# A change to a kernel

A Trainium2 kernel in Tile for eight cores. Each change is traced through the code before it is run; then its result is given, and at the end why.

## The inputs

From the reference program:

~~~python
kernel_name = 'mk_prb_d1_jaxref_r4_e2b38f'
~~~

The reference program's inputs, by name, type and shape, before any split over the cores:

~~~text
L0_attn_hidden_states: bfloat16 [2, 4096, 512]
L0_attn_Wq: bfloat16 [512, 512]
L0_attn_Wk: bfloat16 [512, 512]
L0_attn_Wv: bfloat16 [512, 512]
L0_attn_Wb: bfloat16 [512, 16]
L0_attn_o_norm_weight: bfloat16 [32]
L0_attn_Wo: bfloat16 [512, 512]
L0_ffn_gate_w: bfloat16 [512, 1536]
L0_ffn_up_w: bfloat16 [512, 1536]
L0_ffn_down_w: bfloat16 [1536, 512]
L0_ffn_gate_scale: bfloat16 [1536]
L0_ffn_up_scale: bfloat16 [1536]
L0_ffn_down_scale: bfloat16 [512]
~~~

## The kernel

This version passes the check below.

~~~python
from concourse import mybir
import concourse.bass as bass
from concourse.masks import make_identity
from concourse.kernels.custom_comms.mesh import tile_mesh_allgather_device
from concourse.kernels.custom_comms.operand import get_peer_info
from concourse.libnrt import PhysicalAddress, logical_to_physical_core_id
BF = mybir.dt.bfloat16
F32 = mybir.dt.float32
I32 = mybir.dt.int32
I16 = mybir.dt.int16
ALU = mybir.AluOpType
ACTF = mybir.ActivationFunctionType
AX = mybir.AxisListType
MESH = ("core_a", "core_b", "hbm")
GROUPS = [list(range(8))]
def input_shard_spec():
    return {
        "L0_attn_hidden_states": (None, MESH, None),
        "L0_ffn_gate_w": (None, MESH),
        "L0_ffn_up_w": (None, MESH),
        "L0_ffn_down_w": (None, MESH),
        "L0_ffn_down_scale": (MESH,),
    }
def bc(ap, axis, n):
    a = ap.unsqueeze(axis)
    shape = list(a.shape)
    shape[axis] = n
    return a.to_broadcast(shape)
def rsqrt(nc, pool, x, n, tag):
    v = nc.vector
    y = pool.tile([128, n], F32, name=f"{tag}_y", tag="rs_y", bufs=2)
    t = pool.tile([128, n], F32, name=f"{tag}_t", tag="rs_t", bufs=1)
    h = pool.tile([128, n], F32, name=f"{tag}_h", tag="rs_h", bufs=1)
    v.tensor_single_scalar(out=t[:].bitcast(I32), in_=x[:].bitcast(I32), scalar=1, op=ALU.logical_shift_right)
    v.tensor_scalar(out=y[:].bitcast(I32), in0=t[:].bitcast(I32), scalar1=-1.0, scalar2=float(0x5F3759DF), op0=ALU.mult, op1=ALU.add)
    v.tensor_scalar(out=h[:], in0=x[:], scalar1=-0.5, scalar2=None, op0=ALU.mult)
    for _ in range(2):
        v.tensor_tensor(out=t[:], in0=y[:], in1=y[:], op=ALU.mult)
        v.tensor_tensor(out=t[:], in0=t[:], in1=h[:], op=ALU.mult)
        v.scalar_tensor_tensor(out=y[:], in0=t[:], scalar=1.5, in1=y[:], op0=ALU.add, op1=ALU.mult)
    return y
def kernel(tc, ins, outs):
    nc = tc.nc
    out = outs[0]
    pid = nc.vector.partition_id()
    x_in = ins["L0_attn_hidden_states"]
    PE = nc.tensor
    E = mybir.EngineType
    Q = [slice(32 * q, 32 * q + 32) for q in range(4)]
    H = [slice(0, 64), slice(64, 128)]
    ds_d = nc.dram_tensor("ffn_ds", [98304], BF)
    df_d = nc.dram_tensor("ffn_df", [8 * 98304], BF)
    land = [nc.dram_tensor(f"land{t}", [8, 128, 512], BF) for t in range(8)]
    const = tc.sbuf_pool(name="const", bufs=1)
    sm = tc.sbuf_pool(name="small", bufs=2)
    work = tc.sbuf_pool(name="work", bufs=3)
    big = tc.sbuf_pool(name="bigp", bufs=1)
    ppb = tc.psum_pool(name="ppb", bufs=2)
    pps = tc.psum_pool(name="pps", bufs=3)
    with const as const, sm as sm, work as work, big as big, ppb as ppb, pps as pps:
        def t4(name):
            return big.tile([128, 2048], BF, name=name, tag="t4", bufs=9)
        def nt(name):
            return big.tile([128, 4096], BF, name=name, tag="nt", bufs=4)
        def w1(name):
            return work.tile([128, 1024], BF, name=name, tag="w1", bufs=5)
        def psum2(name):
            return pps.tile([128, 2, 512], F32, name=name, tag="ps")
        turn = [0]
        def evac(out, in_):
            turn[0] += 1
            if turn[0] % 2 == 0:
                nc.vector.tensor_copy(out, in_)
            else:
                nc.scalar.copy(out, in_)
        xe = nt("xe")
        xs = [xe[:, t * 512:t * 512 + 512] for t in range(8)]
        for t in range(8):
            nc.sync.dma_start(out=xs[t], in_=x_in[t // 4, (t % 4) * 128:(t % 4) * 128 + 128, :])
        Wkq = nt("wkq")
        Wv_ = t4("wv")
        W = {"k": Wkq[:, 0:2048], "q": Wkq[:, 2048:4096], "v": Wv_[:]}
        wb = const.tile([128, 4, 16], BF, name="wb")
        for nm in ("k", "q", "v"):
            nc.sync.dma_start(out=W[nm].rearrange("p (k n) -> p k n", k=4),
                              in_=ins["L0_attn_W" + nm].rearrange("(k p) n -> p k n", p=128))
            if nm == "k":
                nc.sync.dma_start(out=wb[:], in_=ins["L0_attn_Wb"].rearrange("(k p) n -> p k n", p=128))
        gsh = t4("gsh")
        ush = t4("ush")
        dsh = t4("dsh")
        dsc = sm.tile([128, 64], BF, name="dsc", bufs=1)
        with nc.allow_non_contiguous_dma(reason="column shards"):
            nc.gpsimd.dma_start(out=gsh[:, 0:768].rearrange("p (k n) -> p k n", k=4),
                                in_=ins["L0_ffn_gate_w"].rearrange("(k p) n -> p k n", p=128))
            nc.gpsimd.dma_start(out=ush[:, 0:768].rearrange("p (k n) -> p k n", k=4),
                                in_=ins["L0_ffn_up_w"].rearrange("(k p) n -> p k n", p=128))
            nc.gpsimd.dma_start(out=dsh[:, 0:768].rearrange("p (k n) -> p k n", k=12),
                                in_=ins["L0_ffn_down_w"].rearrange("(k p) n -> p k n", p=128))
            nc.gpsimd.dma_start(out=dsc[:], in_=ins["L0_ffn_down_scale"][:].partition_broadcast(128))
        ident = const.tile([128, 128], BF, name="ident")
        make_identity(nc, ident[:])
        i32t = const.tile([128, 32], BF, name="i32t")
        i64t = const.tile([128, 64], BF, name="i64t")
        mlow = const.tile([128, 64], BF, name="mlow")
        mupp = const.tile([128, 64], BF, name="mupp")
        minc = const.tile([128, 64], BF, name="minc")
        for q in range(4):
            nc.vector.tensor_copy(i32t[Q[q], :], ident[Q[q], Q[q]])
        for c in range(2):
            nc.vector.tensor_copy(i64t[H[c], :], ident[H[c], H[c]])
        for t, val, cmp, step, mult in ((mlow, -1.0, ALU.is_gt, -1, 1), (mupp, -1.0, ALU.is_gt, 1, -1), (minc, 1.0, ALU.is_ge, 1, -1)):
            nc.gpsimd.memset(t[:], val)
            for c in range(2):
                nc.gpsimd.affine_select(out=t[H[c], :], in_=t[H[c], :], compare_op=cmp, fill=0.0, base=0,
                                        pattern=[[step, 64]], channel_multiplier=mult)
        ind = const.tile([128, 4], BF, name="ind")
        ind32 = const.tile([128, 4], BF, name="ind32")
        nc.vector.memset(ind[:], 0.0)
        nc.vector.memset(ind32[:], 0.0)
        for q in range(4):
            nc.vector.memset(ind[Q[q], q:q + 1], 1.0)
            nc.vector.memset(ind32[Q[q], q:q + 1], 1.0 / 32)
        warm = const.tile([128, 512], BF, name="warm")
        nc.vector.memset(warm[:], 0.0)
        nc.scalar.activation(warm[:, 0:1], warm[:, 0:1], ACTF.Silu)
        wps = ppb.tile([128, 512], F32, name="wps", tag="pb")
        for i in range(16):
            PE.matmul(wps[:], warm[:, 0:128], warm[:], start=True, stop=True)
        xnT = const.tile([128, 4, 8, 128], BF, name="xnT")
        for b in range(2):
            mv = sm.tile([128, 4, 2], F32, name="mv")
            for t in range(4):
                st = sm.tile([128, 6], F32, name="st")
                nc.vector.bn_stats(out=st[:], in_=xs[b * 4 + t])
                nc.vector.bn_aggr(out=mv[:, t, :], in_=st[:])
            ve = sm.tile([128, 4], F32, name="ve")
            nc.vector.tensor_scalar(out=ve[:], in0=mv[:, :, 1], scalar1=1e-5, scalar2=None, op0=ALU.add)
            rstd = rsqrt(nc, sm, ve, 4, "ln")
            for t2 in range(2):
                ps = pps.tile([128, 2, 4, 128], BF, name="pT", tag="ps", padded_shape=[128, 2, 8, 128]) if False else pps.tile([128, 2, 1024], BF, name="pT", tag="ps")
                for j in range(2):
                    t = t2 * 2 + j
                    xn = w1("xn")
                    nc.vector.tensor_scalar(out=xn[:, 0:512], in0=xs[b * 4 + t], scalar1=mv[:, t, 0:1], scalar2=rstd[:, t:t + 1],
                                            op0=ALU.subtract, op1=ALU.mult)
                    for k in range(4):
                        PE.transpose(ps[:, j, k * 128:k * 128 + 128], xn[:, k * 128:k * 128 + 128], ident[:])
                    cp = nc.scalar.copy if j else nc.vector.tensor_copy
                    cp(xnT[:, :, b * 4 + t, :], ps[:, j, 0:512].rearrange("p (k n) -> p k n", k=4))
        wg = const.tile([128, 4, 1536], BF, name="wg")
        wu = const.tile([128, 4, 1536], BF, name="wu")
        for sh in (gsh, ush, dsh):
            qm = t4("qm")
            src, e, m = sh[:, 0:768], sh[:, 1024:1792], qm[:].bitcast(F32)[:, 0:768]
            nc.vector.tensor_single_scalar(out=e.bitcast(I16), in_=src.bitcast(I16), scalar=0x7F80, op=ALU.bitwise_and)
            nc.vector.tensor_scalar(out=m, in0=e, scalar1=2.0 ** -6, scalar2=1.5 * 2.0 ** 20, op0=ALU.max, op1=ALU.mult)
            qs_ = t4("qsum")
            s = qs_[:].bitcast(F32)[:, 0:768]
            nc.gpsimd.tensor_tensor(out=s, in0=m, in1=src, op=ALU.add)
            nc.gpsimd.tensor_tensor(out=src, in0=s, in1=m, op=ALU.subtract)
        dv = dsh[:, 0:768].rearrange("p (k n) -> p k n", k=12)
        nc.gpsimd.tensor_tensor(out=dv, in0=dv, in1=bc(dsc[:], 1, 12), op=ALU.mult)
        nc.gpsimd.dma_start(out=ds_d[:].rearrange("(p f) -> p f", p=128), in_=dsh[:, 0:768])
        wg5 = wg[:].rearrange("p k (r n) -> p k r n", r=8)
        wu5 = wu[:].rearrange("p k (r n) -> p k r n", r=8)
        with tc.collective(replica_groups=GROUPS, shared_outs=[wg[:], wu[:], df_d[:]], sems=3) as cc:
            for sem, dst, full, sh, pat in ((cc.sems[0], wg5, wg[:], gsh[:, 0:768].rearrange("p (k n) -> p k n", k=4), "R p k n -> S p k R n"),
                                            (cc.sems[1], wu5, wu[:], ush[:, 0:768].rearrange("p (k n) -> p k n", k=4), "R p k n -> S p k R n"),
                                            (cc.sems[2], df_d[:], df_d[:], ds_d[:], "R c -> S (R c)")):
                inc = cc.remote_dma_broadcast_einops(dst, sh, remote_sem=sem, repeat=pat)
                cc.wait_inc(sem, inc, acquire=[full])
        wo = const.tile([128, 4, 512], BF, name="wo")
        onw = const.tile([128, 1], BF, name="onw")
        onwf = const.tile([128, 1], F32, name="onwf")
        nc.sync.dma_start(out=wo[:], in_=ins["L0_attn_Wo"].rearrange("(k p) n -> p k n", p=128))
        for q in range(4):
            nc.sync.dma_start(out=onw[Q[q], :], in_=ins["L0_attn_o_norm_weight"][:].unsqueeze(1))
        wd = const.tile([128, 8, 12, 64], BF, name="wd")
        nc.sync.dma_start(out=wd[:], in_=df_d[:].rearrange("(r p k n) -> p r k n", r=8, p=128, k=12))
        gsc = const.tile([128, 12], BF, name="gsc")
        usc = const.tile([128, 12], BF, name="usc")
        gscf = const.tile([128, 12], F32, name="gscf")
        uscf = const.tile([128, 12], F32, name="uscf")
        with nc.allow_non_contiguous_dma(reason="per-channel scales"):
            nc.sync.dma_start(out=gsc[:], in_=ins["L0_ffn_gate_scale"].rearrange("(m p) -> p m", p=128))
            nc.sync.dma_start(out=usc[:], in_=ins["L0_ffn_up_scale"].rearrange("(m p) -> p m", p=128))
        nc.gpsimd.tensor_copy(gscf[:], gsc[:])
        nc.gpsimd.tensor_copy(uscf[:], usc[:])
        nc.gpsimd.tensor_copy(onwf[:], onw[:])
        nc.vector.tensor_scalar(out=wo[:], in0=wo[:], scalar1=onwf[:], scalar2=None, op0=ALU.mult)
        fuse0 = const.tile([128, 12, 512], BF, name="fuse0")
        FU = [[fuse0[:, m] for m in range(12)], []]
        def ffn_gate_up(m, b):
            pg = ppb.tile([128, 512], F32, name="pg", tag="pb")
            pu = ppb.tile([128, 512], F32, name="pu", tag="pb")
            for p_, w_ in ((pg, wg), (pu, wu)):
                for k in range(4):
                    PE.matmul(p_[:], w_[:, k, m * 128:m * 128 + 128], xnT[:, k, b * 4:b * 4 + 4, :], start=k == 0, stop=k == 3)
            sg = work.tile([128, 512], BF, name="sg", bufs=2)
            nc.scalar.activation(sg[:], pg[:], ACTF.Silu, scale=gscf[:, m:m + 1])
            nc.vector.scalar_tensor_tensor(out=FU[b][m], in0=pu[:], scalar=uscf[:, m:m + 1], in1=sg[:],
                                           op0=ALU.mult, op1=ALU.mult)
        send = const.tile([128, 2, 4, 64], BF, name="send")
        ST = [{}, {}]
        qe = const.tile([128, 128], F32, name="qeps")
        def proj(b):
            S = ST[b]
            KQ = big.tile([128, 4, 4, 2, 128], BF, name="KQ", tag="kq", bufs=2)
            K4 = big.tile([128, 4, 16, 32], BF, name="K4", tag="k4", bufs=2)
            X = [big.tile([128, 2, 16, 96], BF, name="X", tag="x6", bufs=4) for _ in range(2)]
            S.update(KQ=KQ, K4=K4, X=X)
            pz = ppb.tile([128, 4, 16], F32, name="pz", tag="pb")
            for t in range(4):
                for k in range(4):
                    PE.matmul(pz[:, t, :], xnT[:, k, b * 4 + t, :], wb[:, k, :], start=k == 0, stop=k == 3)
            th = sm.tile([128, 64], F32, name="th")
            nc.scalar.activation(th[:], pz[:].rearrange("p t h -> p (t h)"), ACTF.Tanh, scale=0.5)
            sx = sm.tile([128, 128], F32, name="sx")
            nc.vector.tensor_scalar(out=sx[:, 64:128], in0=th[:], scalar1=0.5, scalar2=0.5, op0=ALU.mult, op1=ALU.add)
            kraw = []
            for t2 in range(2):
                pk = psum2("pk")
                for j in range(2):
                    for k in range(4):
                        PE.matmul(pk[:, j], xnT[:, k, b * 4 + t2 * 2 + j, :], W["k"][:, k * 512:k * 512 + 512], start=k == 0, stop=k == 3)
                ks = w1("ks")
                nc.scalar.activation(ks[:], pk[:].rearrange("p j n -> p (j n)"), ACTF.Square)
                kr = w1("kr")
                nc.scalar.copy(kr[:], pk[:].rearrange("p j n -> p (j n)"))
                nc.vector.tensor_reduce(out=sx[:, t2 * 32:t2 * 32 + 32], in_=ks[:].rearrange("p (h d) -> p h d", d=32), axis=AX.X, op=ALU.add)
                kraw.append(kr)
            nc.vector.tensor_scalar(out=sx[:, 0:64], in0=sx[:, 0:64], scalar1=1e-24, scalar2=None, op0=ALU.max)
            rs = rsqrt(nc, sm, sx, 128, "kb")
            sqb = sm.tile([128, 64], F32, name="sqb")
            ksc = sm.tile([128, 64], F32, name="ksc")
            nc.vector.tensor_tensor(out=sqb[:], in0=sx[:, 64:128], in1=rs[:, 64:128], op=ALU.mult)
            nc.vector.tensor_tensor(out=ksc[:], in0=sqb[:], in1=rs[:, 0:64], op=ALU.mult)
            for t2 in range(2):
                nc.vector.tensor_tensor(out=K4[:, 2 * t2:2 * t2 + 2].rearrange("p t h d -> p (t h) d"), in0=kraw[t2][:].rearrange("p (h d) -> p h d", d=32),
                                        in1=bc(ksc[:, t2 * 32:t2 * 32 + 32], 2, 32), op=ALU.mult)
                nc.gpsimd.tensor_copy(X[t2][:, :, :, 0:32], K4[:, 2 * t2:2 * t2 + 2])
            for g2 in range(2):
                pq = psum2("pq")
                for j in range(2):
                    g = g2 * 2 + j
                    for k in range(4):
                        PE.matmul(pq[:, j], W["q"][:, k * 512 + g * 128:k * 512 + g * 128 + 128], xnT[:, k, b * 4:b * 4 + 4, :], start=k == 0, stop=k == 3)
                    evac(KQ[:, :, g, :, 64:128], pq[:, j].rearrange("p (t c i) -> p t c i", t=4, c=2))
            yield
            for t in range(4):
                ps = ppb.tile([128, 4, 128], BF, name="pT", tag="pb")
                for g in range(4):
                    PE.transpose(ps[:, g, :], K4[:, t, g * 4:g * 4 + 4].rearrange("p h d -> p (h d)"), ident[:])
                evac(KQ[:, t, :, :, 0:64], ps[:].rearrange("p g (c i) -> p g c i", c=2))
            yield
            V = t4("V")
            Vv = V[:].rearrange("p (t h i) -> p t h i", t=4, h=16)
            S["V"] = Vv
            for t2 in range(2):
                pv = psum2("pv")
                for j in range(2):
                    for k in range(4):
                        PE.matmul(pv[:, j], xnT[:, k, b * 4 + t2 * 2 + j, :], W["v"][:, k * 512:k * 512 + 512], start=k == 0, stop=k == 3)
                vr = w1("vr")
                nc.scalar.activation(vr[:], pv[:].rearrange("p j n -> p (j n)"), ACTF.Silu)
                nc.gpsimd.tensor_tensor(out=Vv[:, 2 * t2:2 * t2 + 2].rearrange("p t h d -> p (t h) d"), in0=vr[:].rearrange("p (h d) -> p h d", d=32),
                                        in1=bc(sqb[:, t2 * 32:t2 * 32 + 32], 2, 32), op=ALU.mult)
            yield
            qs = t4("qs")
            qsv = qs[:].rearrange("p (a c i) -> p a c i", a=16, c=2)
            KQa = KQ[:].rearrange("p t g c x -> p (t g) c x")
            nc.gpsimd.tensor_tensor(out=qsv, in0=KQa[:, :, :, 64:128], in1=KQa[:, :, :, 64:128], op=ALU.mult)
            pqs = ppb.tile([128, 16, 4], F32, name="pqs", tag="pb")
            for tg in range(16):
                PE.matmul(pqs[:, tg, :], qs[:, tg * 128:tg * 128 + 128], ind[:], start=True, stop=True)
            nc.vector.tensor_scalar(out=qe[:, b * 64:b * 64 + 64], in0=pqs[:].rearrange("p a q -> p (a q)"), scalar1=1e-24, scalar2=32.0 * 1e-5, op0=ALU.max, op1=ALU.mult)
            ZE = big.tile([128, 9, 4, 64], BF, name="ZE", tag="ZE", bufs=2)
            S["ZE"] = ZE
            nc.gpsimd.memset(ZE[:, 1:9, :, 0:32], 0.0)
            nc.gpsimd.memset(ZE[:, 0, :, 32:64], 0.0)
            nc.gpsimd.tensor_copy(ZE[:, 0, :, 0:32], bc(i32t[:], 1, 4))
            yield
        def op64(lhsT, rhs, out, flip, acc=None):
            for sh in range(2):
                p = psum2("p64")
                if acc is not None:
                    for r in range(2):
                        for c in range(2):
                            PE.matmul(p[H[r], c].rearrange("p (s i) -> p s i", i=64), i64t[H[c], :], acc[H[c], r, sh * 8:sh * 8 + 8], start=True, stop=False)
                for s_ in range(8):
                    for r in range(2):
                        for c in range(2):
                            o = p[H[r], c] if flip else p[H[c], r]
                            PE.matmul(o[:, s_ * 64:s_ * 64 + 64], lhsT[H[c], r, sh * 8 + s_], rhs[H[c], r, sh * 8 + s_],
                                      start=acc is None, stop=acc is None or s_ == 7)
                evac(out[:, :, sh * 8:sh * 8 + 8], p[:].rearrange("p r (s i) -> p r s i", i=64))
        def op128(lhsT, rhs, out):
            for sq in range(4):
                p = psum2("p128")
                pv = p[:].rearrange("p c (s w i) -> p c s w i", s=4, w=2)
                for r in range(2):
                    for c in range(2):
                        PE.matmul(pv[H[r], c, :, 1], i64t[H[c], :], rhs[H[c], r, sq * 4:sq * 4 + 4, 1], start=True, stop=False, skip_group_check=True)
                for s_ in range(4):
                    for r in range(2):
                        for c in range(2):
                            PE.matmul(pv[H[r], c, s_], lhsT[H[c], r, sq * 4 + s_], rhs[H[c], r, sq * 4 + s_], start=False, stop=s_ == 3, skip_group_check=True)
                evac(out[:, :, sq * 4:sq * 4 + 4].rearrange("p r s w i -> p r (s w i)"), p[:])
        def stream(b, th):
            S = ST[b]
            KQ, K4, X, Vv, ZE = S["KQ"], S["K4"], S["X"][th], S["V"], S["ZE"]
            def m4(name):
                return t4(name)[:].rearrange("p (u s i) -> p u s i", u=2, s=16)
            def n8(name):
                return nt(name)[:].rearrange("p (u s w i) -> p u s w i", u=2, s=16, w=2)
            Ar, N0, M0 = m4("Ar"), m4("N0"), m4("M0")
            for u in range(2):
                for t in range(2):
                    p = psum2("pal")
                    pv = p[:].rearrange("p j (g w i) -> p j g w i", g=4, w=2)
                    for g in range(4):
                        for c in range(2):
                            for j in range(2):
                                q = Q[2 * u + j]
                                PE.matmul(pv[H[c], j, g], KQ[q, 2 * th + t, g, c, 0:64], KQ[q, 2 * th + t, g, c, :], start=True, stop=True)
                    av = Ar[:, u].rearrange("p (j t g) i -> p j t g i", j=2, t=2)
                    nc.scalar.copy(av[:, :, t], pv[:, :, :, 0])
                    xv = X[:, t].rearrange("p (g u j) x -> p u j g x", u=2, j=2)
                    xl_ = xv[:, u, :, :, 32:96]
                    nc.scalar.copy(xl_, pv[:, :, :, 1])
                    nc.gpsimd.tensor_tensor(out=xl_, in0=xl_, in1=minc[:].unsqueeze(1).unsqueeze(1).to_broadcast([128, 2, 4, 64]), op=ALU.mult)
                nc.vector.tensor_tensor(out=N0[:, u], in0=Ar[:, u], in1=bc(mlow[:], 1, 16), op=ALU.mult)
                nc.gpsimd.tensor_tensor(out=M0[:, u], in0=Ar[:, u], in1=bc(mupp[:], 1, 16), op=ALU.mult)
            yield
            NT1 = n8("NT1"); M2 = m4("M2")
            op64(N0, M0, M2, True)
            for sq in range(4):
                p = psum2("p128")
                pv = p[:].rearrange("p c (s w i) -> p c s w i", s=4, w=2)
                for r in range(2):
                    for c in range(2):
                        PE.matmul(pv[H[r], c, :, 1], i64t[H[c], :], N0[H[c], r, sq * 4:sq * 4 + 4], start=True, stop=False, skip_group_check=True)
                        PE.matmul(pv[H[r], c, :, 1], i64t[H[c], :], bc(i64t[H[c], :], 1, 4), start=False, stop=False, skip_group_check=True)
                for s_ in range(4):
                    for r in range(2):
                        for c in range(2):
                            PE.matmul(pv[H[r], c, s_, 0], M0[H[c], r, sq * 4 + s_], N0[H[c], r, sq * 4 + s_], start=False, stop=s_ == 3, skip_group_check=True)
                evac(NT1[:, :, sq * 4:sq * 4 + 4].rearrange("p r s w i -> p r (s w i)"), p[:])
            yield
            NT2 = n8("NT2"); M4 = m4("M4")
            op64(NT1[:, :, :, 0], M2, M4, True)
            op128(M2, NT1, NT2)
            yield
            NT3 = n8("NT3"); M8 = m4("M8")
            op64(NT2[:, :, :, 0], M4, M8, True)
            op128(M4, NT2, NT3)
            yield
            M16 = m4("M16"); T = m4("T")
            op64(NT3[:, :, :, 0], M8, M16, True)
            op64(M8, NT3[:, :, :, 1], T, True, acc=NT3[:, :, :, 1])
            yield
            for sh in range(2):
                p = psum2("pt4")
                for s_ in range(8):
                    for r in range(2):
                        for c in range(2):
                            PE.matmul(p[H[c], r, s_ * 64:s_ * 64 + 64], M16[H[c], r, sh * 8 + s_], T[H[c], r, sh * 8 + s_], start=True, stop=True)
                tv = T[:, :, sh * 8:sh * 8 + 8]
                nc.vector.tensor_tensor(out=tv, in0=p[:].rearrange("p r (s i) -> p r s i", i=64), in1=tv, op=ALU.add)
            yield
            W32 = t4("W32")[:, 0:1024].rearrange("p (u s i) -> p u s i", u=2, s=16)
            for src, last in ((T, False), (W32, True)):
                p = psum2("p32")
                for s_ in range(16):
                    for r in range(2):
                        for c in range(2):
                            PE.matmul(p[H[c], r, s_ * 32:s_ * 32 + 32], M16[H[c], r, s_], src[H[c], r, s_, 0:32], start=True, stop=True)
                pv = p[:].rearrange("p r (s i) -> p r s i", i=32)
                if last:
                    nc.vector.tensor_tensor(out=T[:, :, :, 0:32], in0=pv, in1=T[:, :, :, 0:32], op=ALU.add)
                else:
                    evac(W32, pv)
            yield
            for t in range(2):
                for hh in range(2):
                    p = psum2("pzg")
                    for k in range(4):
                        for j in range(2):
                            h = hh * 8 + j * 4 + k
                            g, hq = h // 4, h % 4
                            for c in range(2):
                                PE.matmul(p[H[c], j, k * 96:k * 96 + 96], T[H[c], hq // 2, (hq % 2) * 8 + t * 4 + g], X[H[c], t, h], start=True, stop=True)
                    evac(X[:, t, hh * 8:hh * 8 + 8].rearrange("p (j k) x -> p j (k x)", j=2), p[:, :, 0:384])
            yield
            p = psum2("pe")
            for t in range(2):
                for g in range(4):
                    for hq in range(4):
                        h = g * 4 + hq
                        for c in range(2):
                            PE.matmul(p[Q[hq], c, (t * 4 + g) * 32:(t * 4 + g) * 32 + 32], X[H[c], t, h, 0:32], Vv[H[c], 2 * th + t, h], start=True, stop=True)
            for c in range(2):
                n0 = 1 + 4 * th + c
                evac(ZE[:, n0:n0 + 3:2, :, 32:64], p[:, c, 0:256].rearrange("p (t g i) -> p t g i", t=2, g=4))
            for t in range(2):
                p = psum2("pf")
                pv = p[:, :, 0:384].rearrange("p c (g x) -> p c g x", g=4)
                for g in range(4):
                    for hq in range(4):
                        h = g * 4 + hq
                        for c in range(2):
                            PE.matmul(pv[Q[hq], c, g], K4[H[c], 2 * th + t, h], X[H[c], t, h], start=True, stop=True)
                kv = KQ[:, 2 * th + t].rearrange("p g c x -> p c g x")
                nc.vector.tensor_tensor(out=kv[:, :, :, 0:32], in0=i32t[:].unsqueeze(1).unsqueeze(1).to_broadcast([128, 2, 4, 32]), in1=pv[:, :, :, 0:32], op=ALU.subtract)
                nc.vector.tensor_tensor(out=kv[:, :, :, 64:128], in0=kv[:, :, :, 64:128], in1=pv[:, :, :, 32:96], op=ALU.subtract)
            yield
            if th == 0:
                S["HO"] = t4("HO")[:].rearrange("p (t g c i) -> p t g c i", t=4, g=4, c=2)
            HO = S["HO"]
            p = psum2("po2")
            for t in range(2):
                for g in range(4):
                    for hq in range(4):
                        h = g * 4 + hq
                        for c in range(2):
                            PE.matmul(p[Q[hq], c, (t * 4 + g) * 64:(t * 4 + g) * 64 + 64], Vv[H[c], 2 * th + t, h], X[H[c], t, h, 32:96], start=True, stop=True)
            evac(HO[:, 2 * th:2 * th + 2].rearrange("p t g c i -> p c (t g) i"), p[:].rearrange("p c (a i) -> p c a i", i=64))
            yield
        def late(b):
            S = ST[b]
            KQ, ZE, HO = S["KQ"], S["ZE"], S["HO"]
            for n in range(8):
                t, c = n // 2, n % 2
                p = psum2("psn")
                pv = p[:, 0, 0:256].rearrange("p (g x) -> p g x", g=4)
                for g in range(4):
                    for hq in range(4):
                        PE.matmul(pv[Q[hq], g], KQ[Q[hq], t, g, c, 0:32], ZE[Q[hq], n, g, :], start=True, stop=True)
                nc.vector.tensor_tensor(out=ZE[:, n + 1], in0=pv, in1=ZE[:, n + 1], op=ALU.add)
                yield
            pt = sm.tile([128, 128], BF, name="pt")
            ptt = sm.tile([128, 128], BF, name="ptt")
            nc.vector.tensor_copy(pt[:].rearrange("p (g i) -> p g i", g=4), ZE[:, 8, :, 0:32])
            nc.vector.transpose(out=ptt[:], in_=pt[:])
            nc.vector.tensor_copy(send[:, b, :, 0:32], ptt[:].rearrange("p (g i) -> p g i", g=4))
            nc.vector.tensor_copy(send[:, b, :, 32:64], ZE[:, 8, :, 32:64])
            yield
        def late2(b):
            S = ST[b]
            KQ, ZE, HO = S["KQ"], S["ZE"], S["HO"]
            QE = t4("QE")[:].rearrange("p (t g c i) -> p t g c i", t=4, g=4, c=2)
            S["QE"] = QE
            for half in (0, 32):
                for t2 in range(2):
                    p = psum2("pqe")
                    pv = p[:].rearrange("p t (c g i) -> p t c g i", c=2, g=4)
                    for t in range(2):
                        for c in range(2):
                            for g in range(4):
                                for hq in range(4):
                                    PE.matmul(pv[Q[hq], t, c, g], ZE[Q[hq], (2 * t2 + t) * 2 + c, g, half:half + 32], KQ[Q[hq], 2 * t2 + t, g, c, 64:128], start=True, stop=True)
                    for t in range(2):
                        if half == 0:
                            evac(QE[:, 2 * t2 + t].rearrange("p g c i -> p c g i"), pv[:, t])
                        else:
                            ho = HO[:, 2 * t2 + t].rearrange("p g c i -> p c g i")
                            nc.vector.tensor_tensor(out=ho, in0=pv[:, t], in1=ho, op=ALU.add)
                    yield
        def run(*gens):
            gens = [list(g_) if isinstance(g_, tuple) else [g_, 1, 0] for g_ in gens]
            n = 0
            while gens:
                for g_ in list(gens):
                    if n < g_[2]:
                        continue
                    for _ in range(g_[1]):
                        if next(g_[0], "end") == "end":
                            gens.remove(g_)
                            break
                n += 1
        def seq(*gens):
            for g_ in gens:
                yield from g_
        def ffn(b, wait=0):
            for _ in range(wait):
                yield
            for m in range(12):
                if b and m % 6 == 0:
                    fz = big.tile([128, 6, 512], BF, name="fuse1", tag="x6", bufs=4)
                    FU[1] += [fz[:, i] for i in range(6)]
                ffn_gate_up(m, b)
                yield
        XL, YX, SSEL = [], [], []
        def xload(b):
            xl = t4("xl")[:].rearrange("p (t n) -> p t n", t=4)
            nc.sync.dma_start(out=xl, in_=x_in[b].rearrange("(t p) n -> p t n", p=128))
            XL.append(xl)
        def exchange(b):
            allz = big.tile([128, 8, 4, 64], BF, name="allz", tag="k4", bufs=2)
            ST[b]["az"] = allz
            tile_mesh_allgather_device(tc, allz[:].rearrange("p r g s -> p r (g s)"), send[:, b].rearrange("p g s -> p (g s)"),
                                       "R p f -> S p R f", replica_groups=GROUPS)
            yield
        def prefix(b):
            az = ST[b]["az"]
            sall_ = w1("sall")
            sall = sall_[:].rearrange("p (r g i) -> p r g i", r=8, g=4)
            nc.gpsimd.memset(sall[:, 0], 0.0)
            nc.vector.tensor_copy(sall[:, 1], az[:, 0, :, 32:64])
            for j in range(1, 7):
                p = psum2("pj")
                pj = p[:, 0, 0:128].rearrange("p (g i) -> p g i", g=4)
                for g in range(4):
                    for hq in range(4):
                        PE.matmul(pj[Q[hq], g, :], az[Q[hq], j, g, 0:32], sall[Q[hq], j, g, :], start=True, stop=True)
                nc.vector.tensor_tensor(out=sall[:, j + 1], in0=pj, in1=az[:, j, :, 32:64], op=ALU.add)
                yield
            ssel = const.tile([128, 4, 32], BF, name=f"ssel{b}")
            nc.vector.tensor_copy(ssel[:].rearrange("p g i -> p (g i)"), sall_[:][:, bass.ds(pid * 128, 128)])
            SSEL.append(ssel)
            yield
        def attn_out(b):
            S = ST[b]
            OTv = t4("OT")[:].rearrange("p (t g n) -> p t g n", t=4, g=4)
            S["OT"] = OTv
            QEv = S["QE"].rearrange("p t g c i -> p t g (c i)")
            HOv = S["HO"].rearrange("p t g c i -> p t g (c i)")
            osq = t4("osq")[:].rearrange("p (t g n) -> p t g n", t=4, g=4)
            for g2 in range(2):
                p = psum2("pot")
                for j in range(2):
                    for hq in range(4):
                        PE.matmul(p[Q[hq], j].rearrange("p (t n) -> p t n", t=4), SSEL[b][Q[hq], 2 * g2 + j, :], QEv[Q[hq], :, 2 * g2 + j], start=True, stop=True)
                for j in range(2):
                    g = 2 * g2 + j
                    nc.vector.tensor_tensor(out=OTv[:, :, g], in0=p[:, j].rearrange("p (t n) -> p t n", t=4), in1=HOv[:, :, g], op=ALU.add)
                    nc.scalar.activation(osq[:, :, g], OTv[:, :, g], ACTF.Square)
                yield
            pos = psum2("pos")
            for t in range(4):
                for g in range(4):
                    PE.matmul(pos[:, 0, (t * 4 + g) * 4:(t * 4 + g) * 4 + 4], osq[:, t, g], ind32[:], start=True, stop=True)
            r2 = sm.tile([128, 64], F32, name="r2")
            nc.vector.tensor_tensor(out=r2[:], in0=pos[:, 0, 0:64], in1=qe[:, b * 64:b * 64 + 64], op=ALU.add)
            rr = rsqrt(nc, sm, r2, 64, "ro")
            rb = t4("rb")[:].rearrange("p (a i) -> p a i", i=32)
            nc.vector.tensor_copy(rb, bc(rr[:], 2, 32))
            yield
            for t2 in range(2):
                p = psum2("pbr")
                for j in range(2):
                    for g in range(4):
                        a0 = ((2 * t2 + j) * 4 + g) * 4
                        PE.matmul(p[:, j, g * 128:g * 128 + 128], rb[:, a0:a0 + 4, :].rearrange("p a i -> p (a i)"), ident[:], start=True, stop=True)
                ov = OTv[:, 2 * t2:2 * t2 + 2].rearrange("p t g n -> p (t g n)")
                nc.vector.tensor_tensor(out=ov, in0=p[:].rearrange("p j n -> p (j n)"), in1=ov, op=ALU.mult)
                yield
        def down(b, t, py, first, last):
            for m in range(12):
                PE.matmul(py[:].rearrange("p (r n) -> p r n", r=8), FU[b][m][:, t * 128:t * 128 + 128], wd[:, :, m], start=first and m == 0, stop=last and m == 11)
        def mix(b, t, py, first, last):
            for g in range(4):
                PE.matmul(py[:], ST[b]["OT"][:, t, g], wo[:, g, :], start=first and g == 0, stop=last and g == 3)
        def tiles0():
            for t in range(4):
                py = ppb.tile([128, 512], F32, name="py", tag="pb")
                down(0, t, py, True, False)
                mix(0, t, py, False, True)
                nc.vector.tensor_tensor(out=XL[0][:, t], in0=py[:], in1=XL[0][:, t], op=ALU.add)
                yield
        def down1():
            yx = nt("yx")[:].bitcast(F32).rearrange("p (t n) -> p t n", t=4)
            YX.append(yx)
            for t in range(4):
                py = ppb.tile([128, 512], F32, name="py", tag="pb")
                down(1, t, py, True, True)
                nc.vector.tensor_tensor(out=yx[:, t], in0=py[:], in1=XL[1][:, t], op=ALU.add)
                yield
        def tiles1():
            for t in range(4):
                py = ppb.tile([128, 512], F32, name="pw", tag="pb")
                mix(1, t, py, True, True)
                nc.vector.tensor_tensor(out=XL[1][:, t], in0=py[:], in1=YX[0][:, t], op=ALU.add)
                yield
        run(proj(0))
        run(stream(0, 0), stream(0, 1), proj(1), (ffn(0), 1, 1))
        run(stream(1, 0), stream(1, 1), (seq(late(0), exchange(0), late2(0), prefix(0)), 3, 0), ffn(1))
        xload(0)
        run(late(1), attn_out(0))
        run(exchange(1))
        xload(1)
        run(late2(1), tiles0())
        run(prefix(1), down1())
        run(attn_out(1))
        run(tiles1())
        with tc.collective(replica_groups=GROUPS, shared_outs=[l[:, :, :] for l in land], sems=8) as cc:
            for arm in tc.SwitchCoreId([E.Pool, E.SP], n=128):
                r = arm.logical % 8
                core = [PhysicalAddress.from_phys(logical_to_physical_core_id(arm.logical - r + k), node_id=arm.node_id_4) for k in range(8)]
                if r:
                    info = get_peer_info(arm.pa, core[0])
                    for t in range(8):
                        cc.remote_dma(land[t][r], XL[t // 4][:, t % 4], remote_sem=cc.sems[t], pid=info.peer_pid, routing_id=info.peer_routing_id,
                                      dma_engine_mask=info.peer_dma_mask)
                else:
                    total = sum(get_peer_info(core[k], core[0]).peer_dma_mask.bit_count() for k in range(1, 8))
                    cc.wait_entry_barrier(synchronizes=[l[:, :, :] for l in land])
                    for t in range(8):
                        cc.wait_inc(cc.sems[t], total, acquire=[land[t][:, :, :]])
                    for t in range(8):
                        b, n0 = t // 4, (t % 4) * 128
                        nc.sync.dma_start(out=out[b, n0:n0 + 128, :], in_=XL[t // 4][:, t % 4])
                        ov = out[b].rearrange("(r q p) d -> q r p d", r=8, q=4)
                        nc.sync.dma_start(out=ov[t % 4, 1:8], in_=land[t][1:8])
~~~

## The check

Each version is built for the chip and then run in the instruction-level simulator with its race detector on. The run must end, and the outputs must be finite and agree with the reference within bounds. A version can fail by a data race, a semaphore race, a deadlock, NaN or inf, wrong values, a read of memory that it has not written, or a refusal by the build. The simulator fills memory that was never written with NaN and refuses most reads of bytes that still belong to an earlier tile. Tile gives a tile its slot at its first write; tiles of one tag take their slots in the order in which the code first writes them, while other ready work may be reordered; a deadlock over slots is found when the kernel is built. The race detector takes semaphore waits and drains, with what follows from them, as order. Queue order serves between TensorE's matmuls and transposes, except in the row-tile case below; on another engine it does not order a compute instruction's write after an earlier compute instruction's read, whatever the distance. It also counts as data races, when nothing orders them, two engines on one PSUM bank and 32-partition quadrant, reads included; two matmuls from different row tiles of one tiling mode into one bank and quadrant; and two Pool instructions in which different Q7 cores both read or both write the same 16 partitions, the cores being counted from each operand's start partition. A wait on an engine's compute instruction covers its earlier compute instructions. Most reads of SBUF or PSUM bytes last written under another tensor's name are refused, padding included.

## Change 1, to the kernel above

~~~diff
--- before.py
+++ after.py
@@ -193,14 +193,17 @@
         FU = [[fuse0[:, m] for m in range(12)], []]
         def ffn_gate_up(m, b):
             pg = ppb.tile([128, 512], F32, name="pg", tag="pb")
-            pu = ppb.tile([128, 512], F32, name="pu", tag="pb")
-            for p_, w_ in ((pg, wg), (pu, wu)):
-                for k in range(4):
-                    PE.matmul(p_[:], w_[:, k, m * 128:m * 128 + 128], xnT[:, k, b * 4:b * 4 + 4, :], start=k == 0, stop=k == 3)
+            for k in range(4):
+                PE.matmul(pg[:], wg[:, k, m * 128:m * 128 + 128], xnT[:, k, b * 4:b * 4 + 4, :], start=k == 0, stop=k == 3)
             sg = work.tile([128, 512], BF, name="sg", bufs=2)
             nc.scalar.activation(sg[:], pg[:], ACTF.Silu, scale=gscf[:, m:m + 1])
+            yield
+            pu = ppb.tile([128, 512], F32, name="pu", tag="pb")
+            for k in range(4):
+                PE.matmul(pu[:], wu[:, k, m * 128:m * 128 + 128], xnT[:, k, b * 4:b * 4 + 4, :], start=k == 0, stop=k == 3)
             nc.vector.scalar_tensor_tensor(out=FU[b][m], in0=pu[:], scalar=uscf[:, m:m + 1], in1=sg[:],
                                            op0=ALU.mult, op1=ALU.mult)
+            yield
         send = const.tile([128, 2, 4, 64], BF, name="send")
         ST = [{}, {}]
         qe = const.tile([128, 128], F32, name="qeps")
@@ -210,6 +213,11 @@
             K4 = big.tile([128, 4, 16, 32], BF, name="K4", tag="k4", bufs=2)
             X = [big.tile([128, 2, 16, 96], BF, name="X", tag="x6", bufs=4) for _ in range(2)]
             S.update(KQ=KQ, K4=K4, X=X)
+            ZE = big.tile([128, 9, 4, 64], BF, name="ZE", tag="ZE", bufs=2)
+            S["ZE"] = ZE
+            nc.gpsimd.memset(ZE[:, 1:9, :, 0:32], 0.0)
+            nc.gpsimd.memset(ZE[:, 0, :, 32:64], 0.0)
+            nc.gpsimd.tensor_copy(ZE[:, 0, :, 0:32], bc(i32t[:], 1, 4))
             pz = ppb.tile([128, 4, 16], F32, name="pz", tag="pb")
             for t in range(4):
                 for k in range(4):
@@ -230,6 +238,7 @@
                 nc.scalar.copy(kr[:], pk[:].rearrange("p j n -> p (j n)"))
                 nc.vector.tensor_reduce(out=sx[:, t2 * 32:t2 * 32 + 32], in_=ks[:].rearrange("p (h d) -> p h d", d=32), axis=AX.X, op=ALU.add)
                 kraw.append(kr)
+                yield
             nc.vector.tensor_scalar(out=sx[:, 0:64], in0=sx[:, 0:64], scalar1=1e-24, scalar2=None, op0=ALU.max)
             rs = rsqrt(nc, sm, sx, 128, "kb")
             sqb = sm.tile([128, 64], F32, name="sqb")
@@ -247,13 +256,7 @@
                     for k in range(4):
                         PE.matmul(pq[:, j], W["q"][:, k * 512 + g * 128:k * 512 + g * 128 + 128], xnT[:, k, b * 4:b * 4 + 4, :], start=k == 0, stop=k == 3)
                     evac(KQ[:, :, g, :, 64:128], pq[:, j].rearrange("p (t c i) -> p t c i", t=4, c=2))
-            yield
-            for t in range(4):
-                ps = ppb.tile([128, 4, 128], BF, name="pT", tag="pb")
-                for g in range(4):
-                    PE.transpose(ps[:, g, :], K4[:, t, g * 4:g * 4 + 4].rearrange("p h d -> p (h d)"), ident[:])
-                evac(KQ[:, t, :, :, 0:64], ps[:].rearrange("p g (c i) -> p g c i", c=2))
-            yield
+                yield
             V = t4("V")
             Vv = V[:].rearrange("p (t h i) -> p t h i", t=4, h=16)
             S["V"] = Vv
@@ -266,6 +269,12 @@
                 nc.scalar.activation(vr[:], pv[:].rearrange("p j n -> p (j n)"), ACTF.Silu)
                 nc.gpsimd.tensor_tensor(out=Vv[:, 2 * t2:2 * t2 + 2].rearrange("p t h d -> p (t h) d"), in0=vr[:].rearrange("p (h d) -> p h d", d=32),
                                         in1=bc(sqb[:, t2 * 32:t2 * 32 + 32], 2, 32), op=ALU.mult)
+                yield
+            for t in range(4):
+                ps = ppb.tile([128, 4, 128], BF, name="pT", tag="pb")
+                for g in range(4):
+                    PE.transpose(ps[:, g, :], K4[:, t, g * 4:g * 4 + 4].rearrange("p h d -> p (h d)"), ident[:])
+                evac(KQ[:, t, :, :, 0:64], ps[:].rearrange("p g (c i) -> p g c i", c=2))
             yield
             qs = t4("qs")
             qsv = qs[:].rearrange("p (a c i) -> p a c i", a=16, c=2)
@@ -275,12 +284,6 @@
             for tg in range(16):
                 PE.matmul(pqs[:, tg, :], qs[:, tg * 128:tg * 128 + 128], ind[:], start=True, stop=True)
             nc.vector.tensor_scalar(out=qe[:, b * 64:b * 64 + 64], in0=pqs[:].rearrange("p a q -> p (a q)"), scalar1=1e-24, scalar2=32.0 * 1e-5, op0=ALU.max, op1=ALU.mult)
-            ZE = big.tile([128, 9, 4, 64], BF, name="ZE", tag="ZE", bufs=2)
-            S["ZE"] = ZE
-            nc.gpsimd.memset(ZE[:, 1:9, :, 0:32], 0.0)
-            nc.gpsimd.memset(ZE[:, 0, :, 32:64], 0.0)
-            nc.gpsimd.tensor_copy(ZE[:, 0, :, 0:32], bc(i32t[:], 1, 4))
-            yield
         def op64(lhsT, rhs, out, flip, acc=None):
             for sh in range(2):
                 p = psum2("p64")
@@ -489,8 +492,7 @@
                 if b and m % 6 == 0:
                     fz = big.tile([128, 6, 512], BF, name="fuse1", tag="x6", bufs=4)
                     FU[1] += [fz[:, i] for i in range(6)]
-                ffn_gate_up(m, b)
-                yield
+                yield from ffn_gate_up(m, b)
         XL, YX, SSEL = [], [], []
         def xload(b):
             xl = t4("xl")[:].rearrange("p (t n) -> p t n", t=4)
@@ -556,44 +558,74 @@
                 ov = OTv[:, 2 * t2:2 * t2 + 2].rearrange("p t g n -> p (t g n)")
                 nc.vector.tensor_tensor(out=ov, in0=p[:].rearrange("p j n -> p (j n)"), in1=ov, op=ALU.mult)
                 yield
-        def down(b, t, py, first, last):
+        def down(b, t, py, last):
             for m in range(12):
-                PE.matmul(py[:].rearrange("p (r n) -> p r n", r=8), FU[b][m][:, t * 128:t * 128 + 128], wd[:, :, m], start=first and m == 0, stop=last and m == 11)
-        def mix(b, t, py, first, last):
+                PE.matmul(py[:].rearrange("p (r n) -> p r n", r=8), FU[b][m][:, t * 128:t * 128 + 128], wd[:, :, m], start=m == 0, stop=last and m == 11)
+                if m % 4 == 3:
+                    yield
+        def mix(b, t, py, first):
             for g in range(4):
-                PE.matmul(py[:], ST[b]["OT"][:, t, g], wo[:, g, :], start=first and g == 0, stop=last and g == 3)
+                PE.matmul(py[:], ST[b]["OT"][:, t, g], wo[:, g, :], start=first and g == 0, stop=g == 3)
         def tiles0():
             for t in range(4):
                 py = ppb.tile([128, 512], F32, name="py", tag="pb")
-                down(0, t, py, True, False)
-                mix(0, t, py, False, True)
+                yield from down(0, t, py, False)
+                mix(0, t, py, False)
                 nc.vector.tensor_tensor(out=XL[0][:, t], in0=py[:], in1=XL[0][:, t], op=ALU.add)
                 yield
         def down1():
+            xload(1)
             yx = nt("yx")[:].bitcast(F32).rearrange("p (t n) -> p t n", t=4)
             YX.append(yx)
             for t in range(4):
                 py = ppb.tile([128, 512], F32, name="py", tag="pb")
-                down(1, t, py, True, True)
+                yield from down(1, t, py, True)
                 nc.vector.tensor_tensor(out=yx[:, t], in0=py[:], in1=XL[1][:, t], op=ALU.add)
-                yield
         def tiles1():
             for t in range(4):
                 py = ppb.tile([128, 512], F32, name="pw", tag="pb")
-                mix(1, t, py, True, True)
+                mix(1, t, py, True)
                 nc.vector.tensor_tensor(out=XL[1][:, t], in0=py[:], in1=YX[0][:, t], op=ALU.add)
-                yield
-        run(proj(0))
-        run(stream(0, 0), stream(0, 1), proj(1), (ffn(0), 1, 1))
-        run(stream(1, 0), stream(1, 1), (seq(late(0), exchange(0), late2(0), prefix(0)), 3, 0), ffn(1))
-        xload(0)
-        run(late(1), attn_out(0))
-        run(exchange(1))
-        xload(1)
-        run(late2(1), tiles0())
-        run(prefix(1), down1())
-        run(attn_out(1))
-        run(tiles1())
+        fill, owed = [None], [0.0]
+        def pump(k):
+            owed[0] += k
+            while owed[0] >= 1:
+                owed[0] -= 1
+                next(fill[0], None)
+        def drive(streams, chain, per):
+            streams = list(streams)
+            while streams:
+                for g_ in list(streams):
+                    if next(g_, "end") == "end":
+                        streams.remove(g_)
+                        continue
+                    pump(per)
+                    next(chain, None)
+        def rest(chain, per):
+            for _ in chain:
+                pump(per)
+        with tc.manual_schedule(engines={E.PE}):
+            p0, p1 = proj(0), proj(1)
+            for _ in range(7):
+                next(p0)
+            fill[0] = seq(p1, p0, ffn(0))
+            drive([stream(0, 0), stream(0, 1)], iter(()), 1.6)
+            fill[0] = seq(fill[0], ffn(1))
+            chain = seq(late(0), exchange(0), late2(0), prefix(0), attn_out(0))
+            drive([stream(1, 0), stream(1, 1)], chain, 1.1)
+            xload(0)
+            rest(chain, 1)
+            fill[0] = seq(fill[0], tiles0())
+            rest(late(1), 1)
+            for _ in exchange(1):
+                pass
+            fill[0] = seq(fill[0], down1())
+            rest(late2(1), 1)
+            rest(prefix(1), 1)
+            rest(attn_out(1), 1)
+            for _ in fill[0]:
+                pass
+            tiles1()
         with tc.collective(replica_groups=GROUPS, shared_outs=[l[:, :, :] for l in land], sems=8) as cc:
             for arm in tc.SwitchCoreId([E.Pool, E.SP], n=128):
                 r = arm.logical % 8
~~~

### Trace

1. The hunks in order.
   - `ffn_gate_up` becomes a generator: the gate half, a yield, then the up half (tags `pb`, `sg`).
   - `ZE` and its Pool writes move to the head of `proj`.
   - `proj` yields after each K, q and V pair. The `pT` transposes move after V, and the last yield goes.
   - `ffn` delegates to the generator.
   - `down` yields every four m and loses `first`; `mix` loses `last`; `tiles0`, `down1` and `tiles1` follow, with `xload(1)` inside `down1`.
   - The `run` calls become `pump`, `drive` and `rest` inside `tc.manual_schedule(engines={E.PE})`.

2. Does `for _ in range(7): next(p0)` stop in the right place? The yields in `proj` are two (K), two (q), two (V) and one after the transposes, seven in all. After seven calls KQ(0) holds `0:64` and `64:128`, and K4, X, V and ZE exist under `S`. `stream` therefore finds every key and every byte of KQ(0) written. What is missing is p0's tail: `qs`, `pqs` and `qe[:, 0:64]`.

3. Can that tail read a q that is already changed? `stream` overwrites it in step 9: `nc.vector.tensor_tensor(out=kv[:, :, :, 64:128], ... op=ALU.subtract)`. The tail sits behind p1 in `seq(p1, p0, ffn(0))`. Fill calls 1 to 7 are p1's yields; call 8 finishes p1, runs p0's tail and reaches the first ffn yield. At 1.6 per stream step the calls are 1, 2, 1, 2, 2, so call 8 comes after the fifth step in all, that is step 3 of stream (0,0); rounding can delay it by one step at most. Stream (0,0) reaches step 9 as the seventeenth. The square is emitted first, and the dependence of the later Vector write on the Pool read is tracked by Tile. Values stay right.

4. Is p1 complete before stream (1,·)? It ends at call 8, long before stage B. Twenty steps give 32 calls (31 if rounding is unkind). ffn(0) has 24 yields, so call 31 reaches its last. An exhausted `fill[0]` returns None, and any remainder is kept by `seq(fill[0], ffn(1))`.

5. Tag `t4`, nine slots, live tiles in code order.
   - Stage A starts with wv and V0. Stream (0,0) step 1 adds Ar, N0, M0: five, then four as Ar dies. Stream (0,1) step 1 makes seven, then six.
   - Step 2 adds M2 and drops N0 and M0. V1 arrives at fill call 5, and wv dies at call 6. Call 8 adds the two `qs` in turn: V0, V1, M4, M2' and one make five.
   - Step 5 of the second stream holds V0, V1, M16, T, M8', M16', T': seven. W32 gives seven. HO follows.
   - Stage B holds V1 and HO0. The chain's eleventh call allocates QE after s0 step 6: V1, HO0, M16, T, M16', T', QE are seven; W32 makes eight. That is the peak, one below nine.
   - After the streams: HO0, QE0, HO1, xl0, then OT, osq, rb make seven. The end, with OT0 dead after `tiles0`, is lower.
   Code order is thus a feasible order, and fixing PE to it creates no slot cycle here.

6. Other SBUF tags.
   - `nt` (four): wkq is last read at fill call 4, after s0 step 2. NT1, NT1', NT2 are three at step 3; yx comes when all are dead.
   - `x6` (four): X0 pair and X1 pair. `fuse1` first writes in ffn(1), which fill reaches only in stage B, when both stream-0 generators have issued their `po2` reads.
   - `k4` (two): allz(0) follows the pf reads of K4(0); allz(1) follows those of K4(1).
   - `w1` (five): kr0 stays over two yields, with ks and kr1 coming between them; only one `proj` runs at a time, and `sall` comes in stage B.
   - `sg` has two slots and one live tile across its yield. `sx` has two, one per batch.

7. PSUM. `pg` is read by the Silu before the yield, `pu` within its own part. `py` in `down` lives across yields, but chain pieces use only `ps`, and fill is serial, so `pb` has one long-lived tile of its two. Could other starts clear `py`'s written-bits? The Trainium skill's page on PSUM says a `first_mm` clears a bank by quadrants; `py` owns its bank, so the streams' starts land elsewhere. `mix(0, t, py, False)` continues without start and stops at g == 3, so the sum is one group. Each `ps` tile is evacuated within the step that allocates it, three slots being enough. Reuse of a slot by another row-tile layout passes through its evacuation, which waits on the earlier matmuls.

8. `ZE` early: Pool memset of `[:, 1:9, :, 0:32]`, memset of `[:, 0, :, 32:64]`, copy of i32t into the remaining part of entry 0. The three regions are disjoint, all start at partition 0, and i32t was written in the set-up. The rest, `32:64` of entries 1 to 8, comes from the two streams before `late` reads it: late(0) starts in stage B, late(1) after stage B. The operands are SBUF, legal for Pool.

9. Chain order in stage B. late has 9 yields, exchange 1, late2 4, prefix 7, attn_out 5: 26. Twenty run beside the streams; `xload(0)` follows, and `rest` runs the last six. The 22 fill calls leave two or so of ffn(1)'s 24, which those six absorb. Only then does `tiles0` join the fill, with OT(0) set and XL[0] present. The first `down(0)` reads fuse0, complete by then.

10. The tail. late(1) pumps nine of `tiles0`'s 16; exchange(1) runs through its one yield; late2(1) gives 13. prefix(1) crosses call 17, which enters `down1`: `xload(1)` appends XL[1], and fuse1 is complete. attn_out(1) finds SSEL[1] appended. The remaining fill is drained before the plain call `tiles1()`, so YX[0] is full. The final sends read XL as before. The collectives get no new semaphore, and the two exchanges keep their order.

11. Does fixing PE order starve anything? PE waits at late(0), then exchange(0) and prefix(0), all on data produced earlier in code; no producer lies later. The printed lines do not show the inside of `manual_schedule`, and the Trainium skill does not say.

12. Forecast. No fault was found. The riskiest new access is p0's late read of KQ `64:128` against the in-place subtract; it is closed by fill call 8 coming before step 9, with Tile tracking the pair. The next is `t4` at eight of nine. The version is expected to pass, with small doubt about the manual order.

Verdict before the run: it passes the check (chance of passing: 83 in 100).

### Result

The version passed the check.

## Why change 1 passed

A near version deadlocked:

~~~text
concourse.bass_interp.DeadlockException: Deadlock detected!
Tile fuse1_2852 (needed by I-3002, InstTensorScalarPtr from kernel.py::204) is waiting for a slot of tag 'x6' of pool 'bigp' (bufs=4); all of that tag's slots are held by X_368, X_369, X_604, X_605.
Tile pg_3153 (needed by I-3154, InstMatmult from kernel.py::197) is waiting for a slot of tag 'pb' of pool 'ppb' (bufs=2); all of that tag's slots are held by pu_2997, pu_3147.
If the tiles on a line above must be live at the same time, raise bufs= for their tag or give some of them another tag.
[cut]
~~~

From that version to this one:

~~~diff
--- before.py
+++ after.py
@@ -587,9 +587,11 @@
                 mix(1, t, py, True)
                 nc.vector.tensor_tensor(out=XL[1][:, t], in0=py[:], in1=YX[0][:, t], op=ALU.add)
-        fill = [None]
+        fill, owed = [None], [0.0]
         def pump(k):
-            for _ in range(k):
+            owed[0] += k
+            while owed[0] >= 1:
+                owed[0] -= 1
                 next(fill[0], None)
-        def drive(streams, chain=iter(()), per=2):
+        def drive(streams, chain, per):
             streams = list(streams)
             while streams:
@@ -600,5 +602,4 @@
                     pump(per)
                     next(chain, None)
-            return chain
         def rest(chain, per):
             for _ in chain:
@@ -608,10 +609,12 @@
             for _ in range(7):
                 next(p0)
-            fill[0] = seq(p1, p0, ffn(0), ffn(1))
-            drive([stream(0, 0), stream(0, 1)])
-            chain = drive([stream(1, 0), stream(1, 1)], seq(late(0), exchange(0), late2(0), prefix(0), attn_out(0)))
+            fill[0] = seq(p1, p0, ffn(0))
+            drive([stream(0, 0), stream(0, 1)], iter(()), 1.6)
+            fill[0] = seq(fill[0], ffn(1))
+            chain = seq(late(0), exchange(0), late2(0), prefix(0), attn_out(0))
+            drive([stream(1, 0), stream(1, 1)], chain, 1.1)
             xload(0)
+            rest(chain, 1)
             fill[0] = seq(fill[0], tiles0())
-            rest(chain, 1)
             rest(late(1), 1)
             for _ in exchange(1):
~~~

The easiest place to break is tag `x6`, `bufs=4`: two X pairs fill it, and `fuse1` takes a slot only when an X of batch 0 is last read, by the `po2` matmuls of the two batch-0 streams. With PE in code order, ffn(1) from its third `pg` on must therefore come after the first of those: the two `pb` slots can hold two stalled `pu`, no more.

Each stream yields ten times, so a drive makes 20 steps. The near version pumped 2 per step from `seq(p1, p0, ffn(0), ffn(1))`. p1 has 7 yields and ffn(0) 24, so call 32, in step 16, entered ffn(1); `po2` comes in steps 19 and 20. The first product into `fuse1` (I-3002) could not start, as X_368, X_369, X_604 and X_605 held the tag. So `pu_2997` was never freed; `pu_3147` took the other `pb` slot, and `pg_3153` stopped PE ahead of `po2`. That is the message's cycle.

Here `fill[0] = seq(p1, p0, ffn(0))` has no ffn(1); `fill[0] = seq(fill[0], ffn(1))` stands after the first drive, so an early end only returns None. The kernel before the change began `ffn(1)` in the third `run`. The rule, that slots go in code order and a PE queue fixed by hand cannot step over a stalled matmul, comes from the check's text and the message. A rate of 1.6 with the old joined seq was not run.

On a chip. No chip run of this version is shown, and a pass in the simulator leaves that open.

The trace in hindsight. The forecast was right. Step 6 decided it: fuse1 first writes "only in stage B, when both stream-0 generators have issued their po2 reads", which is what the near version lacked; step 4 adds that an exhausted fill returns None. One count in step 5 is loose: HO0 and QE0 are last read before rb is written, so after the streams at most six `t4` tiles are live, not seven, and the end also reaches six; the peak of eight stands. The other recounts agree: 7 yields of proj, 31 fill yields in stage A (a call 32 only returns None), 26 chain yields, 16 yields of tiles0, and eight of nine `t4` slots.

Step 11 rested on the unprinted inside of `manual_schedule`; the run settles that doubt for this order. Step 12 ranked the KQ read and `t4` as riskiest, but the tight place was `x6` together with the two `pb` slots.

To carry over. When a change fixes the TensorE order by hand and mixes in filler work, count the filler calls against the step that last reads the tiles whose slots the filler needs. A stalled consumer also holds its PSUM slots, and these can stop the queue ahead of that last read.
